# A change to a kernel

A Trainium2 kernel in raw Bass for eight cores. Each change is traced through the code before it is run; then its result is given, and at the end why.

## The inputs

From the reference program:

~~~python
kernel_name = 'mk_prb_d1_jaxref_r4_2d4126'
~~~

The reference program's inputs, by name, type and shape, before any split over the cores:

~~~text
L0_attn_x: float32 [8, 512, 256]
L0_attn_W_q: float32 [256, 256]
L0_attn_b_q: float32 [256]
L0_attn_W_k: float32 [256, 256]
L0_attn_b_k: float32 [256]
L0_attn_W_v: float32 [256, 256]
L0_attn_b_v: float32 [256]
L0_attn_W_o: float32 [256, 256]
L0_attn_b_o: float32 [256]
L0_attn_rel_k_table: float32 [5, 16]
L0_attn_rel_v_table: float32 [5, 16]
L0_ffn_W_r: float32 [256, 256]
L0_ffn_W_k: float32 [256, 256]
L0_ffn_W_v: float32 [256, 256]
L0_ffn_mu_r: float32 [256]
L0_ffn_mu_k: float32 [256]
~~~

## The kernel

This version passes the check below. Parts that the changes do not touch are left out, as marked.

~~~python
from contextlib import ExitStack
import numpy as np
import concourse.bass as bass
from concourse import mybir
F32 = mybir.dt.float32
F16 = mybir.dt.float16
ALU = mybir.AluOpType
AX = mybir.AxisListType
ACT = mybir.ActivationFunctionType
CORES = 8
P = 128
SEQ, E = 512, 256
HEADS, HD = 16, 16
CH = E // P
TB = SEQ // P
GROUP = 4
NG = HEADS // GROUP
PAIRS = HEADS // 2
SCALE = 0.25
M_UNIT = 64.0
TWO_UNITS = float(np.full(2, M_UNIT, np.float16).view(np.float32)[0])
MASKED = -1e30
EPS = 1e-5
M_ROW = 3 * HD
APART = 64
KEY_AT = [768, 0, 512, 384]
HEAD_COLS = 1280
STACK_ROWS = 64
SETS = [(pair, 1) for pair in range(PAIRS)]
SET_OF = list(range(PAIRS))
EARLY_SETS = 2
SHIFT = 112
(B_Q, B_K, B_V, REL_0, REL_1, REL_2, MU_R, MU_K, REL_V0) = range(0, 18, 2)
COLS = 18
WARM_UP = 12
STEPS = 64
LAST = 128
FILLS = [[(0, 0)], [(3, 384), (1, 0)], [(2, 0)]]
PV_ORDER = [0, 1, 3, 2]
POOL_ORDER = [
    ("low", 0, 0), ("prod", 0, 0), ("prod", 0, 1), ("low", 0, 1), ("low", 1, 0), ("low", 1, 1), ("prod", 1, 0),
    ("prod", 1, 1), ("sides", 0), ("residual", 0), ("residual", 1), ("mask", 0, 0), ("mask", 0, 1), ("mask", 0, 3),
    ("sides", 1), ("mask", 0, 2), ("near", 0, 0), ("near", 0, 1), ("mask", 1, 0), ("mask", 1, 1), ("mask", 1, 3),
    ("near", 0, 2), ("near", 1, 0), ("mask", 1, 2), ("mask", 2, 0), ("mask", 2, 1), ("mask", 2, 3), ("mask", 2, 2),
    ("near", 0, 3), ("mask", 3, 0), ("mask", 3, 1), ("near", 1, 1), ("near", 1, 2), ("near", 1, 3), ("mask", 3, 3),
    ("mask", 3, 2), ("near", 2, 0), ("mask", 4, 0), ("near", 2, 1), ("mask", 4, 1), ("near", 2, 2), ("mask", 4, 3),
# ... lines 47 to 50 left out
SP_ORDER = [
# ... lines 52 to 57 left out
PE_AT = {
# ... lines 59 to 73 left out
    71: [("pv", 3, 0), ("pv", 3, 1)], 72: [("pv", 3, 3), ("pv", 3, 2)], 73: [("o", 0), ("heads", 3)],
    74: [("o", 1), ("yT", 1, 0)], 75: [("yT", 1, 1), ("o", 2)], 76: [("o", 3)],
}
ACT_AT = {
    1: [("take_k_near", 1)], 3: [("take_k", 1)], 4: [("mask_pair", 2)], 5: [("take_q", 1)],
    9: [("relu", 0), ("mask_pair", 3)], 11: [("v", 0)], 13: [("band", 0)], 16: [("relu", 1)], 17: [("m_row", 0)],
    19: [("m_row", 1)], 21: [("v", 1)], 23: [("exp", 0, 0)], 24: [("exp", 0, 1)], 26: [("exp", 0, 2), ("exp", 0, 3)],
    28: [("exp", 0, 4)], 29: [("band", 1)], 30: [("tanh", 0)], 31: [("exp", 1, 0)], 32: [("m_row", 2), ("exp", 1, 1)],
# ... lines 82 to 85 left out
    55: [("exp", 4, 3)], 56: [("exp", 4, 4), ("exp", 5, 0)], 57: [("band_exp", 2), ("exp", 5, 1)], 58: [("m_row", 6)],
    59: [("oT", 1)], 60: [("exp", 5, 2)], 61: [("exp", 5, 3)], 62: [("exp", 5, 4)], 64: [("exp", 6, 0)],
    65: [("m_row", 7), ("exp", 6, 1)], 66: [("band_exp", 3)], 67: [("exp", 6, 2)], 68: [("exp", 6, 3)],
    69: [("exp", 6, 4), ("yT", 0)], 70: [("exp", 7, 0)], 71: [("exp", 7, 1)], 72: [("oT", 2)], 73: [("exp", 7, 2)],
    74: [("exp", 7, 3)], 75: [("exp", 7, 4)], 79: [("oT", 3)], 84: [("yT", 1)],
}
DVE_AT = {
    11: [("square", 0)], 13: [("beside", 0, 0)], 14: [("beside", 0, 1)], 16: [("settle", 0), ("settle", 1)],
    19: [("square", 1)], 30: [("shift", 0), ("settle", 2)], 32: [("settle", 3)], 34: [("shift", 1)], 38: [("beside", 1, 0)],
    42: [("beside", 1, 1)], 44: [("settle", 4), ("ffn", 0)], 49: [("settle", 5), ("denom", 0)], 50: [("invert", 0)],
    55: [("shift", 2), ("settle", 6)], 56: [("ffn", 1)], 64: [("denom", 1), ("settle", 7)],
    65: [("shift", 3), ("normalise", 0)], 66: [("invert", 1), ("normalise", 1)], 67: [("denom", 2), ("invert", 2)],
    68: [("normalise", 2), ("denom", 3)], 69: [("invert", 3), ("normalise", 3)], 70: [("yT_end",), ("out", 0)],
    71: [("out", 1)],
}
def mixer_block(nc, x, w_qk_in, w_rest_in, cols_in_dram, rows_in_dram, out):
    with ExitStack() as ctx:
        def sb(name, shape, dt=F32):
            return ctx.enter_context(nc.sbuf_tensor(name, shape, dt))
        def sem(name):
            return ctx.enter_context(nc.semaphore(name))
# ... lines 107 to 123 left out
        k_own_bias, k_prev_bias = sb("k_own_bias", [P, CH]), sb("k_prev_bias", [P, CH])
        rest_r, rest_k = sb("rest_r", [P, CH]), sb("rest_k", [P, CH])
        v_bias = sb("v_bias", [P, CH])
# ... lines 127 to 135 left out
        split_q = [nc.dram_tensor(f"split_q{c}", (2 * P, SEQ), F16, kind="Internal").ap() for c in range(CH)]
        split_k = [nc.dram_tensor(f"split_k{c}", (2 * P, SEQ), F16, kind="Internal").ap() for c in range(CH)]
        band = [sb(f"band{c}", [P, 2 * 8 * TB + 1])[:, 1:].rearrange("p (a h t) -> p a h t", a=2, h=8) for c in range(CH)]
        beside = [sb(f"beside{c}", [P, 8, TB]) for c in range(CH)]
# ... lines 140 to 148 left out
        v0 = sb("v0", [P, TB, HEADS, 2 * HD])
        v_own, v_next, v_prev = (sb(n, [P, TB, E]) for n in ("v_own", "v_next", "v_prev"))
        oT = [sb(f"oT{g}", [P, SEQ]) for g in range(NG)]
        denom, inv = ([sb(f"{n}{g}", [P, TB, GROUP]) for g in range(NG)] for n in ("denom", "inv"))
        num = [sb(f"num{g}", [P, TB * GROUP * HD + 1])[:, 1:].rearrange("p (t h d) -> p t h d", h=GROUP, d=HD) for g in range(NG)]
        y = xn
        yT = sb("yT", [P, CH, SEQ])
        dx, xr, xk = (sb(n, [P, CH, SEQ]) for n in ("dx", "xr", "xk"))
# ... lines 157 to 159 left out
        result = w_sum
        probs = [sb(f"probs{i}", [P, GROUP, HEAD_COLS]) for i in (1, 0)][::-1]
        qf, kf = sb("qf", [P, CH, SEQ]), sb("kf", [P, CH, SEQ])
        k_own, k_prev = sb("k_own", [P, CH, SEQ]), sb("k_prev", [P, CH, SEQ])
        band_prod = sb("band_prod", [P, CH, 2, SEQ])
        def psum(name, *shape):
            return ctx.enter_context(nc.psum_tensor(name, [P, *shape], F32))
        bank = [psum(f"bank{i}", SEQ) for i in range(3)]
        fill_banks = psum("fill_banks", 3, SEQ)
        bank += [fill_banks[:, i, :] for i in range(3)] + [psum(f"bank{i}", SEQ) for i in (6, 7)]
        max_bank, fill_bank, o_bank, turn = bank[0:3], bank[3:6], bank[6], bank[7]
        xn_bank = {(0, 0): bank[6], (1, 0): bank[7], (0, 1): bank[3], (1, 1): bank[1]}
        proj_bank = {(0, 0): bank[4], (1, 0): bank[5], (0, 1): bank[6], (1, 1): bank[7]}
        ffn_k_bank, gate_bank, ffn_v_bank, attn_bank, y_bank = (
            (o_bank, o_bank), (o_bank, o_bank), (turn, turn), (bank[1], bank[2]), (bank[3], turn))
# ... lines 175 to 178 left out
        warm_ready, ident_ready, consts_ready, cols_ready, rows_ready = (
            sem(n) for n in ("warm_ready", "ident_ready", "consts_ready", "cols_ready", "rows_ready"))
# ... lines 181 to 183 left out
        proj_made = [sem("k_made"), sem("q_made")]
        kh_made, kf_made, qf_made, qh_made, q_masked, q_masked_act = (
            sem(n) for n in ("kh_made", "kf_made", "qf_made", "qh_made", "q_masked", "q_masked_act"))
        k_near_made = sem("k_near_made")
        low_made, split_stored, stack_loaded = [sem("k_low_made"), sem("q_low_made")], [], []
        for c in range(CH):
            split_stored.append([sem(f"stored_{n}{c}") for n in ("kh", "qh", "kl", "ql")])
            stack_loaded.append(sem(f"stack_loaded{c}"))
        prod_made, pairs_summed, band_taken, beside_made = (
            sem(n) for n in ("prod_made", "pairs_summed", "band_taken", "beside_made"))
        max_scored = [sem("first_max_scored"), sem("second_max_scored")]
        max_taken, m_rounded, m_turned, m_copied, band_shifted, band_exped = (
            sem(n) for n in ("max_taken", "m_rounded", "m_turned", "m_copied", "band_shifted",
                             "band_exped"))
        m_row = [sem(f"m_row{s}") for s in range(len(SETS))]
        v_made, v_taken, v_sides_made, v_shifted = (
            sem(n) for n in ("v_made", "v_taken", "v_sides_made", "v_shifted"))
        scored = [sem("first_scored"), sem("second_scored")]
        probs_made, probs_masked, o_added, o_taken = (
            sem(n) for n in ("probs_made", "probs_masked", "o_added", "o_taken"))
# ... lines 204 to 206 left out
        y_turned, yT_stored, yT_end_stored, attn_made, summed = (
            sem(n) for n in ("y_turned", "yT_stored", "yT_end_stored", "attn_made", "summed"))
        dx_made, xk_made, xr_made, ffn_k_made, relu_made, squared, gate_made, tanh_made = (
            sem(n) for n in ("dx_made", "xk_made", "xr_made", "ffn_k_made", "relu_made", "squared", "gate_made",
                             "tanh_made"))
# ... lines 212 to 214 left out
        def heads_of(s):
            first, n = SETS[s]
            return 2 * first, 2 * (first + n)
        def in_chunk(s):
            lo, hi = heads_of(s)
            return lo // 8, slice(lo % 8, lo % 8 + hi - lo)
        block = ctx.enter_context(nc.Block())
        @block.sync
        def _(sp):
# ... lines 224 to 235 left out
            def store(c, n):
                src, dst, ready, value = ((kh, split_k, kh_made, c + 1), (qh, split_q, qh_made, c + 1),
                                          (kl, split_k, low_made[0], c + 1), (ql, split_q, low_made[1], c + 1))[n]
                half = n // 2
                sp.wait_ge(ready, value)
                sp.dma_start(dst[c].rearrange("(r l i) t -> l r i t", l=2, i=4)[half], src[:, c, :]).then_inc(split_stored[c][n], 16)
            def load(c, part, b):
                stored, stack, src, slab = (((0,), k_stack, split_k, 0), ((1, 3), q_stack, split_q, 0),
                                            ((1,), q_stack, split_q, 2), ((2,), k_stack, split_k, 2))[part]
                sp.wait_ge(stack_ends, 2)
                for n in stored:
                    sp.wait_ge(split_stored[c][n], 16)
                halves = src[c].rearrange("(b e l i) t -> l b e (i t)", b=2, l=2, i=4)
                rows = (halves[0, b].unsqueeze(1).to_broadcast([HD, 2, 4 * SEQ]),
                        src[c].rearrange("(b r i) t -> b r (i t)", b=2, i=4)[b], halves[0, b], halves[1, b])[part]
                at, height = APART * b + HD * slab, (2 * HD, 2 * HD, HD, HD)[part]
                sp.dma_start(stack[at:at + height, 4 * c:4 * c + 4, :].rearrange("p i t -> p (i t)"),
                             rows).then_inc(stack_loaded[c], 16)
            def store_m(s):
                sp.wait_ge(m_copied, s + 1)
                sp.dma_start(q_stack[M_ROW::APART, s, :].rearrange("b (t q) -> b t q", q=P),
                             mT[s][:, :]).then_inc(m_row[s], 16)
            def shift(n):
                if n == 0:
                    sp.wait_ge(v_sides_made, 2)
                    sp.wait_ge(consts_ready, 5)
                dst, src = ((v_prev[1:SHIFT + 1, :, :], v_next[0:SHIFT, :, :]), (v_prev[SHIFT + 1:P, :, :], v_next[SHIFT:P - 1, :, :]),
                            (v_prev[0:1, 1:TB, :], v_next[P - 1:P, 0:TB - 1, :]))[n]
                sp.dma_start(dst, src).then_inc(v_shifted, 16)
            jobs = dict(store=store, load=load, m=store_m, shift=shift)
            for job, *args in SP_ORDER:
                jobs[job](*args)
            out_rows = out.rearrange("(t p) e -> p t e", p=P)
            for j in range(2):
                sp.wait_ge(summed, j + 1)
                sp.dma_start(out_rows[:, 2 * j:2 * j + 2, :], result[:, 2 * j:2 * j + 2, :]).then_inc(out_stored, 16)
            sp.wait_ge(out_stored, 32)
        @block.gpsimd
        def _(pool):
# ... lines 275 to 299 left out
            nc.gpsimd.memset(v_prev[0:1, 0, :], 0.0).then_inc(consts_ready, 1)
            pool.wait_ge(consts_ready, 5)
            pool.wait_ge(rows_in, 16)
            for dst, r in ((rel_v_own, 2), (rel_v_prev, 1)):
                nc.gpsimd.tensor_tensor(dst[:, :], rel_v_all[:, r, :], rel_v_all[:, 0, :],
                                        ALU.subtract).then_inc(rows_ready, 1)
            pool.wait_ge(cols_ready, 6)
            pool.wait_ge(rows_ready, 2)
            def low_half(c, n):
                whole, high, low, made, high_made = ((kf, kh, kl, kf_made, kh_made), (qf, qh, ql, qf_made, qh_made))[n]
                pool.wait_ge(made, c + 1)
                pool.wait_ge(high_made, c + 1)
                nc.gpsimd.tensor_tensor(low[:, c, :], whole[:, c, :], high[:, c, :], ALU.subtract).then_inc(low_made[n], 1)
            def band_product(c, a):
                pool.wait_ge(k_near_made, 2 * c + 1 + a)
                pool.wait_ge(qf_made, c + 1)
                if a == 0:
                    made = nc.gpsimd.tensor_tensor(band_prod[:, c, 0, :], k_own[:, c, :], qf[:, c, :], ALU.mult)
                else:
                    made = nc.gpsimd.tensor_tensor(band_prod[:, c, 1, 1:SEQ], k_prev[:, c, 0:SEQ - 1], qf[:, c, 1:SEQ], ALU.mult)
                made.then_inc(prod_made, 1)
            def value_sides(n):
                dst, rel = ((v_next, rel_v_prev), (v_own, rel_v_own))[n]
                wide = [P, TB * HEADS, HD]
                pool.wait_ge(v_taken, 2)
                nc.gpsimd.tensor_tensor(dst[:, :, :].rearrange("p t (h d) -> p (t h) d", d=HD),
                                        v0[:, :, :, 0:HD].rearrange("p t h d -> p (t h) d"),
                                        rel[:, :].unsqueeze(1).to_broadcast(wide), ALU.add).then_inc(v_sides_made, 2)
            def mask(pair, j):
                pool.wait_ge(probs_made, 5 * pair + (2, 4, 5, 4)[j])
                width = P if j == TB - 1 else P + 1
                part = probs[pair // 2 % 2][:, 2 * (pair % 2):2 * (pair % 2) + 2, KEY_AT[j]:KEY_AT[j] + width]
                nc.gpsimd.affine_select(out=part, in_=part, compare_op=ALU.is_ge, fill=0.0, base=-2,
                                        pattern=[[0, 2], [1, width]], channel_multiplier=-1).then_inc(probs_masked, 1)
            def near_values(g, step):
# ... lines 335 to 340 left out
                if step == 0:
                    pool.wait_ge(band_exped, g + 1)
                    nc.gpsimd.tensor_tensor(band_sum[g][:, :, :], own_e, prev_e, ALU.add).then_inc(band_step, 1)
                elif step == 1:
                    pool.wait_ge(v_sides_made, 4)
                    if g > 0:
                        pool.wait_ge(band_values, g)
                    nc.gpsimd.tensor_tensor(band_a[:, :, :, :], own, own_e.rearrange("p h t -> p t h").unsqueeze(3).to_broadcast(wide),
                                            ALU.mult).then_inc(band_step, 1)
                elif step == 2:
                    pool.wait_ge(v_shifted, 48)
                    nc.gpsimd.tensor_tensor(band_b[:, :, :, :], prev, prev_e.rearrange("p h t -> p t h").unsqueeze(3).to_broadcast(wide),
                                            ALU.mult).then_inc(band_step, 1)
                else:
                    pool.wait_ge(band_step, 3 * g + 3)
                    nc.gpsimd.tensor_tensor(band_v[g][:, :, :, :], band_a[:, :, :, :], band_b[:, :, :, :],
                                            ALU.add).then_inc(band_values, 1)
            def residual(j):
                w = slice(2 * j, 2 * j + 2)
                nc.gpsimd.tensor_tensor(w_sum[:, w, :], x_nat[:, w, :], b_o_all.unsqueeze(1).to_broadcast([P, 2, E]),
                                        ALU.add).then_inc(residual_made, 1)
            def add_ffn(j):
                w = slice(2 * j, 2 * j + 2)
                pool.wait_ge(ffn_taken, j + 1)
                pool.wait_ge(residual_made, j + 1)
                nc.gpsimd.tensor_tensor(w_sum[:, w, :], w_sum[:, w, :], gate[:, w, :], ALU.add).then_inc(ffn_added, 1)
            jobs = dict(low=low_half, prod=band_product, sides=value_sides, mask=mask, near=near_values, residual=residual,
                        add_ffn=add_ffn)
            for job, *args in POOL_ORDER:
                jobs[job](*args)
        @block.scalar
        def _(act):
            nc.scalar.dma_start(cols[:, :], cols_in_dram).then_inc(cols_in, 16)
            act.wait_ge(warm_ready, 3)
            nc.scalar.activation(table_of_sqrt[:, :], eps_col[:, :], ACT.Sqrt)
            for j in range(2):
                act.wait_ge(aggr_made, j + 1)
                nc.scalar.activation(root[:, 2 * j:2 * j + 2], mean_var[:, 2 * j:2 * j + 2, 1], ACT.Sqrt,
                                     bias=eps_col[:, 0:1]).then_inc(roots_made, 1)
            nc.scalar.activation(table_of_exp[:, :], eps_col[:, :], ACT.Exp)
            for j in range(2):
                act.wait_ge(xn_turned, j + 1)
                at = 1 + 2 * P * j
                nc.scalar.activation(xf[:, 0, at:at + 2 * P], xn_bank[0, j][:, 0:2 * P], ACT.Copy).then_inc(xf_act, 1)
            def take_k(c):
                act.wait_ge(proj_made[0], c + 1)
                act.wait_ge(cols_ready, 6)
                for dst, made in ((kh, kh_made), (kf, kf_made)):
                    nc.scalar.activation(dst[:, c, :], proj_bank[0, c][:, :], ACT.Identity,
                                         bias=k_bias[:, c:c + 1]).then_inc(made, 1)
            def take_k_near(c):
                act.wait_ge(proj_made[0], c + 1)
                act.wait_ge(cols_ready, 6)
                for dst, bias in ((k_own, k_own_bias), (k_prev, k_prev_bias)):
                    nc.scalar.activation(dst[:, c, :], proj_bank[0, c][:, :], ACT.Identity,
                                         bias=bias[:, c:c + 1]).then_inc(k_near_made, 1)
            def take_q(c):
                act.wait_ge(proj_made[1], c + 1)
                act.wait_ge(cols_in, 16)
                for dst, made in ((qh, qh_made), (qf, qf_made)):
                    nc.scalar.activation(dst[:, c, :], proj_bank[1, c][:, :], ACT.Identity,
                                         bias=cols[:, B_Q + c:B_Q + c + 1]).then_inc(made, 1)
            def take_band(c):
                act.wait_ge(pairs_summed, c + 1)
                nc.scalar.activation(band[c][:, :, :, :].rearrange("p a h t -> p (a h) t"),
                                     turn[:, 0:2 * 8 * TB].rearrange("p (t a h) -> p (a h) t", a=2, h=8), ACT.Copy).then_inc(band_taken, 1)
            def mask_pair(i):
                nc.scalar.activation(q_pair[:, i, :], qh[:, 0, :], ACT.Copy, scale=pair_ones[:, i:i + 1]).then_inc(q_masked_act, 1)
            def take_v(j):
                act.wait_ge(v_made, j + 1)
                nc.scalar.activation(v0[:, 2 * j:2 * j + 2, :, 0:HD], fill_bank[j][:, :].rearrange("p (t h d) -> p t h d", t=2, d=HD),
                                     ACT.Copy).then_inc(v_taken, 1)
            def take_m(s):
                lo, hi = heads_of(s)
                act.wait_ge(m_turned, s + 1)
                nc.scalar.activation(mT[s][:, :], turn[0:(hi - lo) * TB, 0:P // 2].bitcast(F16), ACT.Copy).then_inc(m_copied, 1)
                if s < EARLY_SETS:
                    act.wait_ge(m_copied, s + 1)
                    nc.scalar.dma_start(q_stack[M_ROW::APART, s, :].rearrange("b (t q) -> b t q", q=P),
                                        mT[s][:, :]).then_inc(m_row[s], 16)
            def exp_band(g):
                hs = slice(GROUP * g, GROUP * (g + 1))
                act.wait_ge(band_shifted, g + 1)
                nc.scalar.activation(band_exp[:, :, hs, :], band_arg[:, :, hs, :], ACT.Exp, scale=SCALE).then_inc(band_exped, 1)
            def take_oT(g):
                act.wait_ge(o_added, g + 1)
                nc.scalar.activation(oT[g][:, :], o_bank[:, :], ACT.Copy).then_inc(o_taken, 1)
            def take_yT(c):
                act.wait_ge(y_turned, 2 + c)
                tokens = slice(0, SEQ // (1 + c))
                nc.scalar.activation(yT[:, c, tokens], y_bank[1 - c][:, tokens], ACT.Identity, bias=v_bias[:, c:c + 1]).then_inc(yT_stored, 1)
            def relu(c):
                act.wait_ge(ffn_k_made, c + 1)
                nc.scalar.activation(ffn_act[:, c, :], ffn_k_bank[c][:, :], ACT.Relu, scale=0.5).then_inc(relu_made, 1)
            def tanh(j):
                act.wait_ge(gate_made, j + 1)
                nc.scalar.activation(gate[:, 2 * j:2 * j + 2, :].rearrange("p t n -> p (t n)"), gate_bank[j][:, :],
                                     ACT.Tanh, scale=0.5).then_inc(tanh_made, 1)
            def exp_fill(pair, f):
                g, first = pair // 2, 2 * (pair % 2)
                if f == 0 and pair % 2 == 0 and g >= 2:
                    act.wait_ge(o_added, g - 1)
                if f == 4:
                    act.wait_ge(scored[0], 3 * pair + 3)
                    act.wait_ge(scored[1], 3 * pair + 3)
                    dst = probs[g % 2][:, first:first + 2, KEY_AT[2]:KEY_AT[2] + 2 * P]
                    src = fill_banks[:, 1:3, 0:2 * P]
                else:
                    b, j = f % 2, f // 2
                    act.wait_ge(scored[b], 3 * pair + 1 + j)
                    dst, src = probs[g % 2][:, first + b, KEY_AT[j]:KEY_AT[j] + SEQ], fill_bank[f % 3][:, :]
                nc.scalar.activation(dst, src, ACT.Exp, scale=SCALE).then_inc(probs_made, 1)
            jobs = dict(take_k=take_k, take_k_near=take_k_near, take_q=take_q, band=take_band, mask_pair=mask_pair, v=take_v, m_row=take_m,
                        band_exp=exp_band, exp=exp_fill, oT=take_oT, yT=take_yT, relu=relu, tanh=tanh)
            take_q(0)
            take_k(0)
            take_k_near(0)
            act.wait_ge(ones_ready, 2)
            act.wait_ge(qh_made, 1)
            mask_pair(1)
            for n in range(LAST):
# ... lines 462 to 464 left out
        def _(dve):
            dve.wait_ge(ident_ready, 2)
            by_channel = ident[:, :].rearrange("p (b d i) -> p i b d", b=2, i=4)
            nc.vector.tensor_reduce(head_ones[:, :].rearrange("p (i b) -> p i b", b=2), by_channel, AX.X, ALU.add).then_inc(ones_ready, 1)
            nc.vector.tensor_reduce(pair_ones[:, :], by_channel, AX.XY, ALU.add).then_inc(ones_ready, 1)
            for j in range(2):
# ... lines 471 to 490 left out
            def mix(c, dst, rest, made):
                dve.wait_ge(dx_made, c + 1)
                nc.vector.scalar_tensor_tensor(dst[:, c, :], dx[:, c, :], rest[:, c:c + 1], xf[:, c, 1:SEQ + 1], ALU.mult,
                                               ALU.add).then_inc(made, 1)
            dve.wait_ge(xf_act, 2)
            dve.wait_ge(xf_dve, 2)
            for c in range(CH):
                nc.vector.tensor_tensor(dx[:, c, :], xf[:, c, 0:SEQ], xf[:, c, 1:SEQ + 1], ALU.subtract).then_inc(dx_made, 1)
            dve.wait_ge(cols_ready, 6)
            for c in range(CH):
                mix(c, xk, rest_k, xk_made)
            dve.wait_ge(ones_ready, 2)
            dve.wait_ge(qh_made, 1)
            nc.vector.tensor_scalar(q_pair[:, 0, :], qh[:, 0, :], pair_ones[:, 0:1], None, ALU.mult).then_inc(q_masked, 1)
            for c in range(CH):
                mix(c, xr, rest_r, xr_made)
            def near_max(c, step):
                if step == 0:
                    dve.wait_ge(band_taken, c + 1)
                    made = nc.vector.tensor_tensor(beside[c][:, :, :], band[c][:, 0, :, :], band[c][:, 1, :, :], ALU.max)
                else:
                    dve.wait_ge(beside_made, 2 * c + 1)
                    made = nc.vector.tensor_scalar(beside[c][:, :, :], beside[c][:, :, :], -1.0 / M_UNIT, None, ALU.mult)
                made.then_inc(beside_made, 1)
            def settle(s):
                c, eight = in_chunk(s)
                first, n = SETS[s]
                dve.wait_ge(max_taken, 8 * (first + n))
                dve.wait_ge(beside_made, 2 * c + 2)
                nc.vector.scalar_tensor_tensor(m16[s][:, :, :], mx[s][:, :, :], -1.0 / M_UNIT,
                                               beside[c][:, eight, :],
                                               ALU.mult, ALU.min).then_inc(m_rounded, 1)
            def shift_band(g):
                first = GROUP * g % 8
                dve.wait_ge(m_rounded, 2 * g + 2)
                units = m16_all[:, GROUP * g:GROUP * (g + 1), :].unsqueeze(1).to_broadcast([P, 2, GROUP, TB])
                nc.vector.scalar_tensor_tensor(band_arg[:, :, GROUP * g:GROUP * (g + 1), :], units, M_UNIT,
                                               band[g // 2][:, :, first:first + GROUP, :],
                                               ALU.mult, ALU.add).then_inc(band_shifted, 1)
            def take_heads(g):
                src = turn[:, :].rearrange("p (t h d) -> p t h d", t=TB, h=GROUP)
                dve.wait_ge(heads_turned, g + 1)
                dve.wait_ge(band_values, g + 1)
                nc.vector.tensor_tensor(denom[g][:, :, :], src[:, :, :, HD], band_sum[g][:, :, :].rearrange("p h t -> p t h"),
                                        ALU.add).then_inc(denom_made, 1)
                nc.vector.tensor_tensor(num[g][:, :, :, :], src[:, :, :, 0:HD], band_v[g][:, :, :, :],
                                        ALU.add).then_inc(heads_taken, 1)
            def invert(g):
                dve.wait_ge(denom_made, g + 1)
                nc.vector.reciprocal(inv[g][:, :, :], denom[g][:, :, :]).then_inc(inv_made, 1)
            def normalise(g):
                dve.wait_ge(inv_made, g + 1)
                dve.wait_ge(heads_taken, g + 1)
                nc.vector.tensor_tensor(y[:, :, GROUP * g * HD:GROUP * (g + 1) * HD].rearrange("p t (h d) -> p t h d", d=HD),
                                        num[g][:, :, :, :], inv[g][:, :, :].unsqueeze(3).to_broadcast([P, TB, GROUP, HD]),
                                        ALU.mult).then_inc(y_made, 1)
            def take_yT_end():
                dve.wait_ge(y_turned, 4)
                tokens = slice(SEQ // 2, SEQ)
                nc.vector.tensor_scalar(yT[:, 1, tokens], turn[:, tokens], v_bias[:, 1:2], None, ALU.add).then_inc(yT_end_stored, 1)
            def square(c):
                dve.wait_ge(relu_made, c + 1)
                nc.vector.scalar_tensor_tensor(ffn_act[:, c, :], ffn_k_bank[c][:, :], 0.0, ffn_act[:, c, :], ALU.max,
                                               ALU.mult).then_inc(squared, 1)
            def take_ffn(j):
                dve.wait_ge(ffn_v_made, j + 1)
                dve.wait_ge(tanh_made, j + 1)
                half = gate[:, 2 * j:2 * j + 2, :].rearrange("p t n -> p (t n)")
                nc.vector.scalar_tensor_tensor(half, half, 1.0, ffn_v_bank[j][:, :], ALU.add, ALU.mult).then_inc(ffn_taken, 1)
            def take_out(j):
                dve.wait_ge(attn_made, j + 1)
                dve.wait_ge(ffn_added, j + 1)
                w = slice(2 * j, 2 * j + 2)
                nc.vector.tensor_tensor(result[:, w, :].rearrange("p t n -> p (t n)"), attn_bank[j][:, :],
                                        w_sum[:, w, :].rearrange("p t n -> p (t n)"), ALU.add).then_inc(summed, 1)
            jobs = dict(beside=near_max, settle=settle, shift=shift_band, denom=take_heads, invert=invert,
                        normalise=normalise, yT_end=take_yT_end, square=square, ffn=take_ffn, out=take_out)
            for n in range(LAST):
                if n < STEPS:
                    pair, b, qb = n // 8, n % 2, TB - 1 - n % 8 // 2
# ... lines 571 to 573 left out
                    nc.vector.tensor_tensor_reduce(out=max_bank[n % 3][:, 0:width], in0=max_bank[n % 3][:, 0:width],
                                                   in1=key_mask[:, SEQ - width:SEQ], scale=1.0, scalar=MASKED,
                                                   op0=ALU.add, op1=ALU.max,
                                                   accum_out=mx[s][:, 2 * (pair - SETS[s][0]) + b, qb:qb + 1]).then_inc(max_taken, 1)
                for job, *args in DVE_AT.get(n, ()):
                    jobs[job](*args)
        @block.tensor
        def _(pe):
# ... lines 582 to 594 left out
            for j in range(2):
                pe.wait_ge(xf_act, j + 1)
                pe.wait_ge(xf_dve, j + 1)
                for n in (1, 0):
# ... lines 599 to 604 left out
                    if j == 1:
                        last.then_inc(proj_made[n], 1)
            def project(n, c, ci):
                last = nc.tensor.matmul(proj_bank[n, c][:, :], w_qk[:, n, ci, P * c:P * (c + 1)], xf[:, ci, 1:SEQ + 1],
                                        start=(ci == 0), stop=(ci == CH - 1))
                if ci == CH - 1:
                    last.then_inc(proj_made[n], 1)
            def values(i):
                t, ci = i // CH, i % CH
                if i == 0:
                    pe.wait_ge(w_in[2], 16)
                    pe.wait_ge(k_near_made, 2)
                    pe.wait_ge(qf_made, 1)
                last = nc.tensor.matmul(fill_bank[t // 2][:, E * (t % 2):E * (t % 2 + 1)], xf[:, ci, 1 + P * t:1 + P * (t + 1)],
                                        w_v[:, ci, :], start=(ci == 0), stop=(ci == CH - 1))
                if i % 4 == 3:
                    last.then_inc(v_made, 1)
            def sum_pairs(c, t):
                if t == 0:
                    pe.wait_ge(prod_made, 2 * c + 2)
                    pe.wait_ge(consts_ready, 3)
                    pe.wait_ge(ones_ready, 2)
                    pe.wait_ge(*TURN_FREE["pairs", c])
                for a in range(2):
                    at = 8 * (2 * t + a)
                    last = nc.tensor.matmul(turn[:, at:at + 8], band_prod[:, c, a, P * t:P * (t + 1)], head_ones[:, 0:8],
                                            start=True, stop=True)
                if t == TB - 1:
                    last.then_inc(pairs_summed, 1)
            TURN_FREE = {
# ... lines 635 to 640 left out
            def turn_m(s):
                n = SETS[s][1]
                pe.wait_ge(m_rounded, s + 1)
                pe.wait_ge(*TURN_FREE["m", s])
                if s == 0:
                    pe.wait_ge(ident_ready, 3)
                nc.tensor.transpose(turn[0:2 * n * TB, 0:P // 2].bitcast(F16), m16[s][:, :, :].rearrange("p h t -> p (h t)"),
                                    ident16[:, :]).then_inc(m_turned, 1)
            def turn_heads(g):
                pe.wait_ge(o_taken, g + 1)
                pe.wait_ge(*TURN_FREE["heads", g])
                for t in range(TB):
                    last = nc.tensor.transpose(turn[:, P * t:P * (t + 1)], oT[g][:, P * t:P * (t + 1)], ident[:, :])
                last.then_inc(heads_turned, 1)
            def turn_y(c, j):
                pe.wait_ge(y_made, 2 * c + 2)
                if c == 1 and j == 0:
                    pe.wait_ge(probs_made, 5 * PAIRS - 1)
                else:
                    pe.wait_ge(*TURN_FREE["y", c])
                for t in (2 * j, 2 * j + 1):
                    last = nc.tensor.transpose((y_bank[0] if c == 1 and j == 0 else turn)[:, P * t:P * (t + 1)],
                                               y[:, t, P * c:P * (c + 1)], ident[:, :])
                last.then_inc(y_turned, 1)
            def ffn_keys(c, ci):
                if ci == 0:
                    pe.wait_ge(kf_made, CH)
                    pe.wait_ge(*((k_near_made, 4) if c == 0 else (squared, 1)))
                    pe.wait_ge(xk_made, CH)
                    pe.wait_ge(w_in[3], 16)
                last = nc.tensor.matmul(ffn_k_bank[c][:, :], w_rest[:, 1, ci, P * c:P * (c + 1)], xk[:, ci, :],
                                        start=(ci == 0), stop=(ci == CH - 1))
                if ci == CH - 1:
                    last.then_inc(ffn_k_made, 1)
            def gates(i):
                t, ci = i // CH, i % CH
                if i == 0:
                    pe.wait_ge(xr_made, CH)
                    pe.wait_ge(squared, 2)
                if i == 4:
                    pe.wait_ge(tanh_made, 1)
                last = nc.tensor.matmul(gate_bank[t // 2][:, E * (t % 2):E * (t % 2 + 1)],
                                        xr[:, ci, P * t:P * (t + 1)], w_rest[:, 2, ci, :], start=(ci == 0), stop=(ci == CH - 1))
                if i % 4 == 3:
                    last.then_inc(gate_made, 1)
            def ffn_values(i):
                t, ci = i // CH, i % CH
                if i == 0:
                    pe.wait_ge(squared, 2)
                if i % 4 == 0:
                    pe.wait_ge(*TURN_FREE["ffn_v", i // 4])
                last = nc.tensor.matmul(ffn_v_bank[t // 2][:, E * (t % 2):E * (t % 2 + 1)],
                                        ffn_act[:, ci, P * t:P * (t + 1)], w_rest[:, 3, ci, :], start=(ci == 0), stop=(ci == CH - 1))
                if i % 4 == 3:
                    last.then_inc(ffn_v_made, 1)
# ... lines 696 to 727 left out
            def fill(pair, f):
# ... lines 729 to 735 left out
                for j, col in FILLS[f]:
                    for b in range(2):
# ... lines 738 to 741 left out
                        if (j, col) == FILLS[f][-1]:
                            last.then_inc(scored[b], 1)
            def weigh_values(g, j):
                pe.wait_ge(probs_masked, 8 * g + 5 + PV_ORDER.index(j))
                if j == PV_ORDER[0]:
                    if g == 0:
                        pe.wait_ge(tanh_made, 2)
                        pe.wait_ge(consts_ready, 4)
                    else:
                        pe.wait_ge(o_taken, g)
                for i in range(GROUP):
                    last = nc.tensor.matmul(o_bank[32 * i:32 * (i + 1), P * j:SEQ], v0[:, j, GROUP * g + i, :],
                                            probs[g % 2][:, i, KEY_AT[j]:KEY_AT[j] + SEQ - P * j], start=(j == PV_ORDER[0]),
                                            stop=(j == PV_ORDER[-1]), skip_group_check=True)
                if j == PV_ORDER[-1]:
                    last.then_inc(o_added, 1)
            jobs = dict(proj=project, v=values, pairs=sum_pairs, m=turn_m, heads=turn_heads, yT=turn_y,
                        fill=fill, pv=weigh_values, ffn_k=ffn_keys, gate=gates, ffn_v=ffn_values, o=project_out)
# ... lines 760 to 764 left out
def kernel(L0_attn_x, L0_attn_W_q, L0_attn_b_q, L0_attn_W_k, L0_attn_b_k, L0_attn_W_v, L0_attn_b_v, L0_attn_W_o,
# ... lines 766 to 769 left out
    def by_channel(w):
        return np.asarray(w).reshape(CH, P, E).transpose(1, 0, 2)
    def column(v):
        return np.asarray(v).reshape(CH, P).T
# ... lines 774 to 777 left out
    rel_k = [np.tile(np.asarray(L0_attn_rel_k_table)[r], HEADS)[apart] for r in range(3)]
    cols = np.concatenate([column(v) for v in (np.asarray(L0_attn_b_q)[apart], np.asarray(L0_attn_b_k)[apart], L0_attn_b_v, *rel_k, L0_ffn_mu_r, L0_ffn_mu_k,
                                              np.tile(np.asarray(L0_attn_rel_v_table)[0], HEADS))], axis=1)
# ... lines 781 to 785 left out
    args = [nc.dram_tensor("x_dram", (SEQ, E), F32, kind="ExternalInput").ap()]
    args += [nc.dram_tensor(n, a.shape, F32, kind="ExternalInput").ap() for n, a in shared.items()]
    args.append(nc.dram_tensor("out_dram", (SEQ, E), F32, kind="ExternalOutput").ap())
# ... lines 789 to 793 left out
~~~

## The check

Each version is built for the chip and then run in the instruction-level simulator with its race detector on. The run must end, and the outputs must be finite and agree with the reference within bounds. A version can fail by a data race, a semaphore race, a deadlock, NaN or inf, wrong values, a read of memory that it has not written, or a refusal by the build. The simulator fills memory that was never written with NaN and refuses most reads of bytes that still belong to an earlier tile.

## Change 1, to the kernel above

~~~diff
--- before.py
+++ after.py
@@ -38,9 +38,9 @@
 FILLS = [[(0, 0)], [(3, 384), (1, 0)], [(2, 0)]]
 PV_ORDER = [0, 1, 3, 2]
 POOL_ORDER = [
-    ("low", 0, 0), ("prod", 0, 0), ("prod", 0, 1), ("low", 0, 1), ("low", 1, 0), ("low", 1, 1), ("prod", 1, 0),
-    ("prod", 1, 1), ("sides", 0), ("residual", 0), ("residual", 1), ("mask", 0, 0), ("mask", 0, 1), ("mask", 0, 3),
-    ("sides", 1), ("mask", 0, 2), ("near", 0, 0), ("near", 0, 1), ("mask", 1, 0), ("mask", 1, 1), ("mask", 1, 3),
+    ("low", 0, 0), ("low", 0, 1), ("low", 1, 0), ("low", 1, 1),
+    ("sides", 0, 0), ("sides", 0, 1), ("sides", 0, 2), ("sides", 0, 3), ("residual", 0), ("residual", 1), ("mask", 0, 0), ("mask", 0, 1), ("mask", 0, 3),
+    ("sides", 1, 0), ("sides", 1, 1), ("sides", 1, 2), ("sides", 1, 3), ("mask", 0, 2), ("near", 0, 0), ("near", 0, 1), ("mask", 1, 0), ("mask", 1, 1), ("mask", 1, 3),
     ("near", 0, 2), ("near", 1, 0), ("mask", 1, 2), ("mask", 2, 0), ("mask", 2, 1), ("mask", 2, 3), ("mask", 2, 2),
     ("near", 0, 3), ("mask", 3, 0), ("mask", 3, 1), ("near", 1, 1), ("near", 1, 2), ("near", 1, 3), ("mask", 3, 3),
     ("mask", 3, 2), ("near", 2, 0), ("mask", 4, 0), ("near", 2, 1), ("mask", 4, 1), ("near", 2, 2), ("mask", 4, 3),
@@ -74,8 +74,7 @@
     71: [("pv", 3, 0), ("pv", 3, 1)], 72: [("pv", 3, 3), ("pv", 3, 2)], 73: [("o", 0), ("heads", 3)],
     74: [("o", 1), ("yT", 1, 0)], 75: [("yT", 1, 1), ("o", 2)], 76: [("o", 3)],
 }
-ACT_AT = {
-    1: [("take_k_near", 1)], 3: [("take_k", 1)], 4: [("mask_pair", 2)], 5: [("take_q", 1)],
+ACT_AT = { 3: [("take_k", 1)], 4: [("mask_pair", 2)], 5: [("take_q", 1)],
     9: [("relu", 0), ("mask_pair", 3)], 11: [("v", 0)], 13: [("band", 0)], 16: [("relu", 1)], 17: [("m_row", 0)],
     19: [("m_row", 1)], 21: [("v", 1)], 23: [("exp", 0, 0)], 24: [("exp", 0, 1)], 26: [("exp", 0, 2), ("exp", 0, 3)],
     28: [("exp", 0, 4)], 29: [("band", 1)], 30: [("tanh", 0)], 31: [("exp", 1, 0)], 32: [("m_row", 2), ("exp", 1, 1)],
@@ -86,17 +85,23 @@
     55: [("exp", 4, 3)], 56: [("exp", 4, 4), ("exp", 5, 0)], 57: [("band_exp", 2), ("exp", 5, 1)], 58: [("m_row", 6)],
     59: [("oT", 1)], 60: [("exp", 5, 2)], 61: [("exp", 5, 3)], 62: [("exp", 5, 4)], 64: [("exp", 6, 0)],
     65: [("m_row", 7), ("exp", 6, 1)], 66: [("band_exp", 3)], 67: [("exp", 6, 2)], 68: [("exp", 6, 3)],
-    69: [("exp", 6, 4), ("yT", 0)], 70: [("exp", 7, 0)], 71: [("exp", 7, 1)], 72: [("oT", 2)], 73: [("exp", 7, 2)],
-    74: [("exp", 7, 3)], 75: [("exp", 7, 4)], 79: [("oT", 3)], 84: [("yT", 1)],
+    69: [("exp", 6, 4)], 70: [("exp", 7, 0)], 71: [("exp", 7, 1)], 73: [("exp", 7, 2)],
+    74: [("exp", 7, 3)], 75: [("exp", 7, 4)], 84: [("yT",)],
 }
 DVE_AT = {
     11: [("square", 0)], 13: [("beside", 0, 0)], 14: [("beside", 0, 1)], 16: [("settle", 0), ("settle", 1)],
     19: [("square", 1)], 30: [("shift", 0), ("settle", 2)], 32: [("settle", 3)], 34: [("shift", 1)], 38: [("beside", 1, 0)],
     42: [("beside", 1, 1)], 44: [("settle", 4), ("ffn", 0)], 49: [("settle", 5), ("denom", 0)], 50: [("invert", 0)],
     55: [("shift", 2), ("settle", 6)], 56: [("ffn", 1)], 64: [("denom", 1), ("settle", 7)],
-    65: [("shift", 3), ("normalise", 0)], 66: [("invert", 1), ("normalise", 1)], 67: [("denom", 2), ("invert", 2)],
-    68: [("normalise", 2), ("denom", 3)], 69: [("invert", 3), ("normalise", 3)], 70: [("yT_end",), ("out", 0)],
+    65: [("shift", 3), ("normalise", 0)], 66: [("invert", 1), ("normalise", 1)], 67: [("first_yT",), ("oT", 2), ("denom", 2), ("invert", 2)],
+    68: [("normalise", 2), ("oT", 3), ("denom", 3)], 69: [("invert", 3), ("normalise", 3)], 70: [("yT_end",), ("out", 0)],
     71: [("out", 1)],
+    0: [("prod", 0, 0)],
+    1: [("prod", 0, 1)],
+    3: [("prod", 1, 0)],
+    4: [("prod", 1, 1)],
+    7: [("xr", 0)],
+    8: [("xr", 1)],
 }
 def mixer_block(nc, x, w_qk_in, w_rest_in, cols_in_dram, rows_in_dram, out):
     with ExitStack() as ctx:
@@ -160,7 +165,6 @@
         result = w_sum
         probs = [sb(f"probs{i}", [P, GROUP, HEAD_COLS]) for i in (1, 0)][::-1]
         qf, kf = sb("qf", [P, CH, SEQ]), sb("kf", [P, CH, SEQ])
-        k_own, k_prev = sb("k_own", [P, CH, SEQ]), sb("k_prev", [P, CH, SEQ])
         band_prod = sb("band_prod", [P, CH, 2, SEQ])
         def psum(name, *shape):
             return ctx.enter_context(nc.psum_tensor(name, [P, *shape], F32))
@@ -168,6 +172,7 @@
         fill_banks = psum("fill_banks", 3, SEQ)
         bank += [fill_banks[:, i, :] for i in range(3)] + [psum(f"bank{i}", SEQ) for i in (6, 7)]
         max_bank, fill_bank, o_bank, turn = bank[0:3], bank[3:6], bank[6], bank[7]
+        value_bank = (o_bank, o_bank, o_bank, max_bank[0])
         xn_bank = {(0, 0): bank[6], (1, 0): bank[7], (0, 1): bank[3], (1, 1): bank[1]}
         proj_bank = {(0, 0): bank[4], (1, 0): bank[5], (0, 1): bank[6], (1, 1): bank[7]}
         ffn_k_bank, gate_bank, ffn_v_bank, attn_bank, y_bank = (
@@ -184,7 +189,6 @@
         proj_made = [sem("k_made"), sem("q_made")]
         kh_made, kf_made, qf_made, qh_made, q_masked, q_masked_act = (
             sem(n) for n in ("kh_made", "kf_made", "qf_made", "qh_made", "q_masked", "q_masked_act"))
-        k_near_made = sem("k_near_made")
         low_made, split_stored, stack_loaded = [sem("k_low_made"), sem("q_low_made")], [], []
         for c in range(CH):
             split_stored.append([sem(f"stored_{n}{c}") for n in ("kh", "qh", "kl", "ql")])
@@ -196,8 +200,8 @@
             sem(n) for n in ("max_taken", "m_rounded", "m_turned", "m_copied", "band_shifted",
                              "band_exped"))
         m_row = [sem(f"m_row{s}") for s in range(len(SETS))]
-        v_made, v_taken, v_sides_made, v_shifted = (
-            sem(n) for n in ("v_made", "v_taken", "v_sides_made", "v_shifted"))
+        v_made, v_taken, v_shifted = (sem(n) for n in ("v_made", "v_taken", "v_shifted"))
+        v_made_wide = [sem("v_next_made"), sem("v_own_made")]
         scored = [sem("first_scored"), sem("second_scored")]
         probs_made, probs_masked, o_added, o_taken = (
             sem(n) for n in ("probs_made", "probs_masked", "o_added", "o_taken"))
@@ -257,7 +261,7 @@
                              mT[s][:, :]).then_inc(m_row[s], 16)
             def shift(n):
                 if n == 0:
-                    sp.wait_ge(v_sides_made, 2)
+                    sp.wait_ge(v_made_wide[0], TB)
                     sp.wait_ge(consts_ready, 5)
                 dst, src = ((v_prev[1:SHIFT + 1, :, :], v_next[0:SHIFT, :, :]), (v_prev[SHIFT + 1:P, :, :], v_next[SHIFT:P - 1, :, :]),
                             (v_prev[0:1, 1:TB, :], v_next[P - 1:P, 0:TB - 1, :]))[n]
@@ -310,21 +314,11 @@
                 pool.wait_ge(made, c + 1)
                 pool.wait_ge(high_made, c + 1)
                 nc.gpsimd.tensor_tensor(low[:, c, :], whole[:, c, :], high[:, c, :], ALU.subtract).then_inc(low_made[n], 1)
-            def band_product(c, a):
-                pool.wait_ge(k_near_made, 2 * c + 1 + a)
-                pool.wait_ge(qf_made, c + 1)
-                if a == 0:
-                    made = nc.gpsimd.tensor_tensor(band_prod[:, c, 0, :], k_own[:, c, :], qf[:, c, :], ALU.mult)
-                else:
-                    made = nc.gpsimd.tensor_tensor(band_prod[:, c, 1, 1:SEQ], k_prev[:, c, 0:SEQ - 1], qf[:, c, 1:SEQ], ALU.mult)
-                made.then_inc(prod_made, 1)
-            def value_sides(n):
+            def value_sides(n, t):
                 dst, rel = ((v_next, rel_v_prev), (v_own, rel_v_own))[n]
-                wide = [P, TB * HEADS, HD]
-                pool.wait_ge(v_taken, 2)
-                nc.gpsimd.tensor_tensor(dst[:, :, :].rearrange("p t (h d) -> p (t h) d", d=HD),
-                                        v0[:, :, :, 0:HD].rearrange("p t h d -> p (t h) d"),
-                                        rel[:, :].unsqueeze(1).to_broadcast(wide), ALU.add).then_inc(v_sides_made, 2)
+                pool.wait_ge(v_taken, t // 2 + 1)
+                nc.gpsimd.tensor_tensor(dst[:, t, :].rearrange("p (h d) -> p h d", d=HD), v0[:, t, :, 0:HD],
+                                        rel[:, :].unsqueeze(1).to_broadcast([P, HEADS, HD]), ALU.add).then_inc(v_made_wide[n], 1)
             def mask(pair, j):
                 pool.wait_ge(probs_made, 5 * pair + (2, 4, 5, 4)[j])
                 width = P if j == TB - 1 else P + 1
@@ -342,7 +336,7 @@
                     pool.wait_ge(band_exped, g + 1)
                     nc.gpsimd.tensor_tensor(band_sum[g][:, :, :], own_e, prev_e, ALU.add).then_inc(band_step, 1)
                 elif step == 1:
-                    pool.wait_ge(v_sides_made, 4)
+                    pool.wait_ge(v_made_wide[1], TB)
                     if g > 0:
                         pool.wait_ge(band_values, g)
                     nc.gpsimd.tensor_tensor(band_a[:, :, :, :], own, own_e.rearrange("p h t -> p t h").unsqueeze(3).to_broadcast(wide),
@@ -364,7 +358,7 @@
                 pool.wait_ge(ffn_taken, j + 1)
                 pool.wait_ge(residual_made, j + 1)
                 nc.gpsimd.tensor_tensor(w_sum[:, w, :], w_sum[:, w, :], gate[:, w, :], ALU.add).then_inc(ffn_added, 1)
-            jobs = dict(low=low_half, prod=band_product, sides=value_sides, mask=mask, near=near_values, residual=residual,
+            jobs = dict(low=low_half, sides=value_sides, mask=mask, near=near_values, residual=residual,
                         add_ffn=add_ffn)
             for job, *args in POOL_ORDER:
                 jobs[job](*args)
@@ -388,12 +382,6 @@
                 for dst, made in ((kh, kh_made), (kf, kf_made)):
                     nc.scalar.activation(dst[:, c, :], proj_bank[0, c][:, :], ACT.Identity,
                                          bias=k_bias[:, c:c + 1]).then_inc(made, 1)
-            def take_k_near(c):
-                act.wait_ge(proj_made[0], c + 1)
-                act.wait_ge(cols_ready, 6)
-                for dst, bias in ((k_own, k_own_bias), (k_prev, k_prev_bias)):
-                    nc.scalar.activation(dst[:, c, :], proj_bank[0, c][:, :], ACT.Identity,
-                                         bias=bias[:, c:c + 1]).then_inc(k_near_made, 1)
             def take_q(c):
                 act.wait_ge(proj_made[1], c + 1)
                 act.wait_ge(cols_in, 16)
@@ -424,11 +412,11 @@
                 nc.scalar.activation(band_exp[:, :, hs, :], band_arg[:, :, hs, :], ACT.Exp, scale=SCALE).then_inc(band_exped, 1)
             def take_oT(g):
                 act.wait_ge(o_added, g + 1)
-                nc.scalar.activation(oT[g][:, :], o_bank[:, :], ACT.Copy).then_inc(o_taken, 1)
-            def take_yT(c):
-                act.wait_ge(y_turned, 2 + c)
-                tokens = slice(0, SEQ // (1 + c))
-                nc.scalar.activation(yT[:, c, tokens], y_bank[1 - c][:, tokens], ACT.Identity, bias=v_bias[:, c:c + 1]).then_inc(yT_stored, 1)
+                nc.scalar.activation(oT[g][:, :], value_bank[g][:, :], ACT.Copy).then_inc(o_taken, 1)
+            def take_yT():
+                act.wait_ge(y_turned, 3)
+                tokens = slice(0, SEQ // 2)
+                nc.scalar.activation(yT[:, 1, tokens], y_bank[0][:, tokens], ACT.Identity, bias=v_bias[:, 1:2]).then_inc(yT_stored, 1)
             def relu(c):
                 act.wait_ge(ffn_k_made, c + 1)
                 nc.scalar.activation(ffn_act[:, c, :], ffn_k_bank[c][:, :], ACT.Relu, scale=0.5).then_inc(relu_made, 1)
@@ -450,11 +438,10 @@
                     act.wait_ge(scored[b], 3 * pair + 1 + j)
                     dst, src = probs[g % 2][:, first + b, KEY_AT[j]:KEY_AT[j] + SEQ], fill_bank[f % 3][:, :]
                 nc.scalar.activation(dst, src, ACT.Exp, scale=SCALE).then_inc(probs_made, 1)
-            jobs = dict(take_k=take_k, take_k_near=take_k_near, take_q=take_q, band=take_band, mask_pair=mask_pair, v=take_v, m_row=take_m,
+            jobs = dict(take_k=take_k, take_q=take_q, band=take_band, mask_pair=mask_pair, v=take_v, m_row=take_m,
                         band_exp=exp_band, exp=exp_fill, oT=take_oT, yT=take_yT, relu=relu, tanh=tanh)
             take_q(0)
             take_k(0)
-            take_k_near(0)
             act.wait_ge(ones_ready, 2)
             act.wait_ge(qh_made, 1)
             mask_pair(1)
@@ -502,8 +489,13 @@
             dve.wait_ge(ones_ready, 2)
             dve.wait_ge(qh_made, 1)
             nc.vector.tensor_scalar(q_pair[:, 0, :], qh[:, 0, :], pair_ones[:, 0:1], None, ALU.mult).then_inc(q_masked, 1)
-            for c in range(CH):
-                mix(c, xr, rest_r, xr_made)
+            def band_product(c, a):
+                dve.wait_ge(kf_made, c + 1)
+                dve.wait_ge(qf_made, c + 1)
+                dve.wait_ge(consts_ready, 3)
+                bias = (k_own_bias, k_prev_bias)[a]
+                nc.vector.scalar_tensor_tensor(band_prod[:, c, a, a:SEQ], proj_bank[0, c][:, 0:SEQ - a], bias[:, c:c + 1],
+                                               qf[:, c, a:SEQ], ALU.add, ALU.mult).then_inc(prod_made, 1)
             def near_max(c, step):
                 if step == 0:
                     dve.wait_ge(band_taken, c + 1)
@@ -544,6 +536,12 @@
                 nc.vector.tensor_tensor(y[:, :, GROUP * g * HD:GROUP * (g + 1) * HD].rearrange("p t (h d) -> p t h d", d=HD),
                                         num[g][:, :, :, :], inv[g][:, :, :].unsqueeze(3).to_broadcast([P, TB, GROUP, HD]),
                                         ALU.mult).then_inc(y_made, 1)
+            def take_oT(g):
+                dve.wait_ge(o_added, g + 1)
+                nc.vector.tensor_copy(oT[g][:, :], value_bank[g][:, :]).then_inc(o_taken, 1)
+            def take_first_yT():
+                dve.wait_ge(y_turned, 2)
+                nc.vector.tensor_scalar(yT[:, 0, :], turn[:, :], v_bias[:, 0:1], None, ALU.add).then_inc(yT_stored, 1)
             def take_yT_end():
                 dve.wait_ge(y_turned, 4)
                 tokens = slice(SEQ // 2, SEQ)
@@ -563,8 +561,8 @@
                 w = slice(2 * j, 2 * j + 2)
                 nc.vector.tensor_tensor(result[:, w, :].rearrange("p t n -> p (t n)"), attn_bank[j][:, :],
                                         w_sum[:, w, :].rearrange("p t n -> p (t n)"), ALU.add).then_inc(summed, 1)
-            jobs = dict(beside=near_max, settle=settle, shift=shift_band, denom=take_heads, invert=invert,
-                        normalise=normalise, yT_end=take_yT_end, square=square, ffn=take_ffn, out=take_out)
+            jobs = dict(prod=band_product, xr=lambda c: mix(c, xr, rest_r, xr_made), beside=near_max, settle=settle, shift=shift_band, denom=take_heads, invert=invert,
+                        normalise=normalise, yT_end=take_yT_end, oT=take_oT, first_yT=take_first_yT, square=square, ffn=take_ffn, out=take_out)
             for n in range(LAST):
                 if n < STEPS:
                     pair, b, qb = n // 8, n % 2, TB - 1 - n % 8 // 2
@@ -613,8 +611,8 @@
                 t, ci = i // CH, i % CH
                 if i == 0:
                     pe.wait_ge(w_in[2], 16)
-                    pe.wait_ge(k_near_made, 2)
-                    pe.wait_ge(qf_made, 1)
+                    pe.wait_ge(kf_made, 1)
+                    pe.wait_ge(prod_made, 2)
                 last = nc.tensor.matmul(fill_bank[t // 2][:, E * (t % 2):E * (t % 2 + 1)], xf[:, ci, 1 + P * t:1 + P * (t + 1)],
                                         w_v[:, ci, :], start=(ci == 0), stop=(ci == CH - 1))
                 if i % 4 == 3:
@@ -665,7 +663,7 @@
             def ffn_keys(c, ci):
                 if ci == 0:
                     pe.wait_ge(kf_made, CH)
-                    pe.wait_ge(*((k_near_made, 4) if c == 0 else (squared, 1)))
+                    pe.wait_ge(*((prod_made, 4) if c == 0 else (squared, 1)))
                     pe.wait_ge(xk_made, CH)
                     pe.wait_ge(w_in[3], 16)
                 last = nc.tensor.matmul(ffn_k_bank[c][:, :], w_rest[:, 1, ci, P * c:P * (c + 1)], xk[:, ci, :],
@@ -747,10 +745,12 @@
                     if g == 0:
                         pe.wait_ge(tanh_made, 2)
                         pe.wait_ge(consts_ready, 4)
+                    elif g == NG - 1:
+                        pe.wait_ge(max_taken, STEPS)
                     else:
                         pe.wait_ge(o_taken, g)
                 for i in range(GROUP):
-                    last = nc.tensor.matmul(o_bank[32 * i:32 * (i + 1), P * j:SEQ], v0[:, j, GROUP * g + i, :],
+                    last = nc.tensor.matmul(value_bank[g][32 * i:32 * (i + 1), P * j:SEQ], v0[:, j, GROUP * g + i, :],
                                             probs[g % 2][:, i, KEY_AT[j]:KEY_AT[j] + SEQ - P * j], start=(j == PV_ORDER[0]),
                                             stop=(j == PV_ORDER[-1]), skip_group_check=True)
                 if j == PV_ORDER[-1]:
~~~

### Trace

1. The hunks, in order.
- POOL_ORDER drops the four `prod` jobs and splits each `sides` job into four, one per t.
- ACT_AT drops `take_k_near`, `oT` 2, `oT` 3 and `yT` 0. `("yT",)` stays at 84.
- DVE_AT gains `first_yT`, `oT` 2 and `oT` 3, `prod` at 0, 1, 3, 4 and `xr` at 7, 8.
- `k_own`, `k_prev` and `k_near_made` go. `value_bank` names bank 6 three times, then bank 0.
- `v_sides_made` becomes the pair `v_made_wide`. `shift` and near step 1 wait on it.
- The band product moves to Vector and reads PSUM `proj_bank[0, c]`.
- ACT `take_oT` reads `value_bank[g]`. `take_yT` is cut to chunk 1, tokens 0..255.
- Vector gains `take_oT` and `take_first_yT`. The xr mixes move into its step loop.
- PE `values` and `ffn_keys` wait on `prod_made`. `weigh_values` writes `value_bank[g]`; group 3 waits `max_taken` 64.

2. Band product operands. For c=0, a=1, `band_prod[:, 0, 1, 1:512]` takes `proj_bank[0, 0][:, 0:511]` and `qf[:, 0, 1:512]`, 511 elements each. The result is (proj + k_prev_bias) times qf, which the two removed instructions made through `k_prev`. With a=0 all three are 512 long. There is one PSUM tensor input, one SBUF tensor and a pointer scalar; the Trainium skill's PSUM page limits Vector to one PSUM tensor input and does not count pointer scalars. All start at partition 0. The biases are covered by `dve.wait_ge(cols_ready, 6)`, the wait the removed reader used. Legal, same values.

3. Do ACT and Vector meet in banks 4 or 6? `proj_bank[0, 0]` is bank 4 and `proj_bank[0, 1]` is bank 6. `take_k(c)` reads the bank twice, kh then kf, and kf comes last on ACT's FIFO queue. Vector waits `kf_made` c+1, so both reads have ended, and no later ACT reader of that projection remains. `qf_made` c+1 covers qf. Column 0 of the a=1 half is not written here; `sum_pairs` still waits `consts_ready` 3.

4. Can PE overwrite a projection too early? `values` writes banks 3 and 4, and its `prod_made` 2 is met only by (0,0) and (0,1) on Vector's ordered queue, both past bank 4. The dropped `qf_made` 1 is implied, as each of those products waited for it. `ffn_keys` for c=0 writes bank 6 after `prod_made` 4, the end of both c=1 products. `sum_pairs` waits 2 and then 4. The counts fit.

5. Could the early Vector jobs deadlock? Product (1,0) follows reduction 3 and needs `kf_made` 2 and `qf_made` 2, from ACT steps 3 and 5. Those need PE's two second-chunk projections. Vector has by then completed reductions 0..3, so three max banks let PE run some steps ahead. The PE_AT rows placing `proj`, `v` and `ffn_k` are left out, as is `max_scores`. ACT's table puts the second k at 3, the second q at 5, `relu` 0 at 9 and `v` 0 at 11, which suggests PE positions that fit, but the printed lines cannot fix them. No cycle follows from the printed lines; this remains a residual risk.

6. The xr mixes: `mix` waits `dx_made`, and `rest_r` comes with `cols_ready` 6. `gates` waits `xr_made` 2 and `squared` 2, and squares run at Vector steps 11 and 19, later than 7 and 8. No wait turns back on itself.

7. Split value sides. For t=0,1 the wait is `v_taken` 1; for t=2,3 it is 2. `take_v(0)` fills t 0..1, `take_v(1)` fills 2..3. Shapes are [128,16,16] for output, `v0[:, t, :, 0:HD]` and the broadcast of [128,16]. `shift(0)` needs `v_made_wide[0]` at 4, all of `v_next`; near step 1 needs `v_made_wide[1]` at 4, all of `v_own`. Separate semaphores keep one tile's increments from meeting the other's wait. `rows_ready` 2 is waited earlier on Pool. Each `v_own` and `v_next` byte has a writer.

8. `o_taken` now has two incrementing engines. Can a wait be met by the wrong one? ACT gives 1 and 2. Group 2's `weigh_values` waits `o_taken` 2 before the matmuls that raise `o_added` to 3, and Vector's `take_oT(2)` waits 3. ACT's increments therefore precede Vector's, and Vector's two follow queue order. `turn_heads(2)` and `(3)` wait 3 and 4. The order is closed.

9. Bank 0 for group 3. Score steps use `max_bank[n % 3]`, and every reduction increments `max_taken`; 64 means Vector has finished reading and writing all of them. `attn_bank` is banks 1 and 2, and `y_bank` is bank 3 and turn, so nothing printed uses bank 0 later. Group 3 begins with j=0 over columns 0..511, with `start` true, in each of four 32-partition quadrants; j=1, 3, 2 then accumulate. Group 2 stays in bank 6 until copied, and group 3 no longer touches that bank. `take_oT(3)` waits `o_added` 4.

10. `yT_stored` also has two engines. `take_first_yT` sits at Vector 67, and `normalise` 3, which makes `y_made` 4, at 69. `turn_y(1, 0)` waits `y_made` 4, and ACT's `take_yT` waits `y_turned` 3 from it. The Vector increment is therefore first on every schedule. Chunk 1's halves still come from bank 3 (ACT) and turn (`take_yT_end`), 256 tokens each. `v_bias` is read on Vector after its early `cols_ready` 6. `project_out` is partly left out; the total of two increments is unchanged.

11. Does Vector 67 deadlock? `first_yT` needs `y_turned` 2, whose `y_made` 2 comes from `normalise` 0 and 1 at 65 and 66. Only then does `oT` 2 run. If PE placed heads 2 before yT 0, heads 2 would wait `o_taken` 3 behind `first_yT`. The passing order had ACT do `yT` 0 at 69 and `oT` 2 at 72, so PE, unchanged there, must already turn yT 0 first. `oT` 3 at 68 needs PE group 3, which needs `max_taken` 64, ACT's exps and Pool's masks; ACT no longer waits for yT 0 or oT 2 before pair 7. Closed.

12. Can heads 2 overwrite turn during `first_yT`? It waits `o_taken` 3, raised by the Vector instruction queued after `first_yT`. Its bank read is over.

13. Weighing: no certain fault follows. The riskiest new access is group 3 writing bank 0, closed by `pe.wait_ge(max_taken, STEPS)`; next are Vector's reads of banks 4 and 6, closed by `kf_made` and `prod_made`. What remains is a deadlock through the omitted PE_AT rows. The forecast is that the version passes.

Verdict before the run: it passes the check (chance of passing: 85 in 100).

### Result

The version passed the check.

## Why change 1 passed

A near version failed with a data race:

~~~text
PsumBankConflict: PSUM bank conflict (core 0): DVE READ(fill_banks) and the earlier Activation READ(fill_banks) both use PSUM bank 4, partitions 0-31, and nothing orders them: the earlier instruction is Activation instruction #11 and engine DVE is only synchronized with Activation instructions through #10.
Prior Instruction I-346 : ACT Activation out=[dt.float32@kf_set:[[1024, 128], [1, 512]]] in=[dt.float32@fill_banks_set+512:[[1536, 128], [1, 512]], dt.float32@k_bias_set:[[2, 128], [1, 1]], 1, 0] func=ActivationFunctionType.Identity  update:S[kf_made]++1
[cut]
~~~

From that version to this one:

~~~diff
--- before.py
+++ after.py
@@ -97,10 +97,10 @@
     68: [("normalise", 2), ("oT", 3), ("denom", 3)], 69: [("invert", 3), ("normalise", 3)], 70: [("yT_end",), ("out", 0)],
     71: [("out", 1)],
-    1: [("prod", 0, 0)],
-    2: [("prod", 0, 1)],
-    7: [("prod", 1, 0)],
-    8: [("prod", 1, 1)],
-    3: [("xr", 0)],
-    4: [("xr", 1)],
+    0: [("prod", 0, 0)],
+    1: [("prod", 0, 1)],
+    3: [("prod", 1, 0)],
+    4: [("prod", 1, 1)],
+    7: [("xr", 0)],
+    8: [("xr", 1)],
 }
 def mixer_block(nc, x, w_qk_in, w_rest_in, cols_in_dram, rows_in_dram, out):
@@ -491,5 +491,5 @@
             nc.vector.tensor_scalar(q_pair[:, 0, :], qh[:, 0, :], pair_ones[:, 0:1], None, ALU.mult).then_inc(q_masked, 1)
             def band_product(c, a):
-                dve.wait_ge(proj_made[0], c + 1)
+                dve.wait_ge(kf_made, c + 1)
                 dve.wait_ge(qf_made, c + 1)
                 dve.wait_ge(consts_ready, 3)
~~~

`take_k(c)` makes ACT read `proj_bank[0, c]` twice, first for `kh`, then for `kf`. The new `band_product` makes Vector read the same bank. The removed code had only ACT read it for this purpose.

The line that keeps the two engines apart is `dve.wait_ge(kf_made, c + 1)`. `kf_made` rises when ACT's last read of that projection completes.

The near version waited `dve.wait_ge(proj_made[0], c + 1)`, which only shows that PE has finished writing. Its other wait, `qf_made`, does not help at c=0, because ACT runs `take_q(0)` before `take_k(0)`. The message names the resulting pair: the Activation that updates `kf_made`, as #11, against a DVE read of bank 4, with DVE synchronized only through #10. At c=1, `take_k` sits at ACT step 3 and `take_q` at 5, so `qf_made` 2 already followed both reads.

The rule comes from the message and agrees with the Trainium skill's PSUM page: two engines on one bank and quadrant collide, two reads included.

PE is held off the same banks by `pe.wait_ge(prod_made, 2)` before `values` and `prod_made` 4 before `ffn_keys` for c=0. The passing run supports these orders in the simulator; the chip was not run.

The trace in hindsight. The forecast was right. Step 3 decided it: it saw that `kf` is ACT's last read of each projection and that Vector waits `kf_made` c+1, exactly what the near version lacked. Step 5 rested on the left-out PE_AT rows and `max_scores`, and step 10 partly on `project_out`. The pass settles the deadlock doubt left by step 5 for the simulator. The final ranking put bank 0 in group 3 first as the riskiest access and the shared projection banks second; the near run shows the second was the place that actually broke.

To carry over. When a second engine starts to read a PSUM bank directly, check that its wait covers the other engine's last read of that bank, not only the matmul that filled it. Check this for each chunk, since queue order may protect one chunk and not another.
